# A change to a kernel

A Trainium2 kernel in raw Bass. Each change is traced through the code before it is run; then its result is given, and at the end why.

## The inputs

From the reference program:

~~~python
kernel_name = 'mk_gnn_preln_d1_gnn_r64_b75b6d'
_drawn_inputs = setup_inputs
def setup_inputs(seed: int=0):
    np.random.seed(seed)
    _w = jnp.asarray
    def _rec_inputs():
        import jax
        import jax.numpy as jnp
        _gk = jax.random.key(seed)
        x = -0.000202 + 1 * jax.random.normal(jax.random.fold_in(_gk, 1), (100000, 128), jnp.float32)
        src = jax.random.randint(jax.random.fold_in(_gk, 2), (50000,), 0, 100000, jnp.int32)
        dst = jax.random.randint(jax.random.fold_in(_gk, 3), (50000,), 0, 100000, jnp.int32)
        _o = jnp.argsort(dst, stable=True)
        src = src[_o]
        dst = dst[_o]
        edge_type_4 = jax.random.randint(jax.random.fold_in(_gk, 12), (50000,), 0, 4, jnp.int32)
        return (x, src, dst, edge_type_4)
    x, src, dst, edge_type_4 = _rec_inputs()
    def _L0_gnn_setup():
        import jax, jax.numpy as jnp
        import numpy as np
        N_NODES = 50000
        N_EDGES = 10000
        HIDDEN = 128
        EDGE_TYPES = 4
        key = jax.random.key(seed)
        ks = jax.random.split(key, 12)
        H, T = (HIDDEN, EDGE_TYPES)
        s1 = 1.0 / np.sqrt(2 * H)
        s2 = 1.0 / np.sqrt(H)
        return {'x': jax.random.normal(ks[0], (N_NODES, H), dtype=jnp.float32), 'edge_index': jax.random.randint(ks[1], (2, N_EDGES), 0, N_NODES, dtype=jnp.int64), 'edge_type': jax.random.randint(ks[2], (N_EDGES,), 0, T, dtype=jnp.int64), 'W1': jax.random.uniform(ks[3], (T, 2 * H, H), jnp.float32, -s1, s1), 'b1': jax.random.uniform(ks[4], (T, H), jnp.float32, -s1, s1), 'W2': jax.random.uniform(ks[5], (T, H, H), jnp.float32, -s2, s2), 'b2': jax.random.uniform(ks[6], (T, H), jnp.float32, -s2, s2), 'W_ih': jax.random.uniform(ks[7], (3 * H, H), jnp.float32, -s2, s2), 'W_hh': jax.random.uniform(ks[8], (3 * H, H), jnp.float32, -s2, s2), 'b_ih': jax.random.uniform(ks[9], (3 * H,), jnp.float32, -s2, s2), 'b_hh': jax.random.uniform(ks[10], (3 * H,), jnp.float32, -s2, s2)}
    _L0_gnn_all = _L0_gnn_setup()
    _L0_gnn_in = {k: v for k, v in _L0_gnn_all.items() if k in ('W1', 'b1', 'W2', 'b2', 'W_ih', 'W_hh', 'b_ih', 'b_hh')}
    del _L0_gnn_all
    return {'x': x, 'src': src, 'dst': dst, 'edge_type_4': edge_type_4, 'L0_gnn_W1': _L0_gnn_in['W1'], 'L0_gnn_b1': _L0_gnn_in['b1'], 'L0_gnn_W2': _L0_gnn_in['W2'], 'L0_gnn_b2': _L0_gnn_in['b2'], 'L0_gnn_W_ih': _L0_gnn_in['W_ih'], 'L0_gnn_W_hh': _L0_gnn_in['W_hh'], 'L0_gnn_b_ih': _L0_gnn_in['b_ih'], 'L0_gnn_b_hh': _L0_gnn_in['b_hh']}
def setup_inputs(seed=0):
    import zlib
    import numpy as np
    out = dict(_drawn_inputs(seed))
    spreads = {}
    factors = {'L0_gnn_b1': 27.024, 'L0_gnn_b2': 6.062, 'L0_gnn_b_hh': 4.909, 'L0_gnn_b_ih': 2.683}
    for name, (base, spread) in spreads.items():
        noise = np.random.default_rng([zlib.crc32(name.encode()), seed]).standard_normal(out[name].shape)
        drawn = base * np.exp(spread * noise) if base else spread * noise
        out[name] = jnp.asarray(drawn.astype(out[name].dtype))
    for name, factor in factors.items():
        out[name] = (out[name] * factor).astype(out[name].dtype)
    return out
~~~

## The kernel

This version passes the check below. Parts that the changes do not touch are left out, as marked.

~~~python
from contextlib import ExitStack
import concourse.bass as bass
from concourse import mybir
F32 = mybir.dt.float32
F32R = mybir.dt.float32r
I32 = mybir.dt.int32
ALU = mybir.AluOpType
ACT = mybir.ActivationFunctionType
AX_X = mybir.AxisListType.X
P = 128
D = 128
TYPES = 4
TILES = 4
GROUP = TILES * P
HALF = GROUP // 2
WIN = 64
EPS = 1e-5
RSQRT_SEED = 0x5F3759DF
CAP_TILES = 102
CAP = CAP_TILES * P
UNITS = 2 * CAP_TILES
PITCH = 272
ROW = 2 * D + 1
TAG = 2 * D
UNROLL = 8
HEAD = 64
LAG = 20
AHEAD = 7
MARGIN = 5
PIECES = (32, 16, 8)
FIRST_PIECES = (26, 13)
LONGEST = PIECES[0]
FIRST_HALVES = (0, 2, 1, 4, 3, 6, 5, 7)
VALUE_BITS = 17
KEY_ONE = 1 << 29
PICK_OPS = 22
SPAN = (1 << 12) - 1
WRITE_FROM = 16
WRITE_EVERY = 4
WRITE_HEAD = 112
LIST_HEAD = 128
LN_COLS = 32
LN_ROOTS = 12
VECTOR_ROOTS = 16
def pieces_of(k):
    return FIRST_PIECES if k == 0 else PIECES
def left_writes(job):
    return sum(len(pieces_of(n // TYPES)) for n in range(job % 2, job + 1, 2))
def groups_of(rows):
    return -(-rows // GROUP)
def due(value):
    return not isinstance(value, int) or value > 0
def within(g, count):
    return not isinstance(g, int) or 0 <= g < count
def uses(g, slot, ring, inc):
    return (g - slot) * (inc // ring) + inc
def pipeline(nc, eng, last, loop_end, step, head=HEAD):
    for i in range(0, head):
        step(i, i % UNROLL)
    with nc.Fori(head, loop_end - UNROLL + 1, UNROLL, engines=[eng.engine], hint_back_edge=True) as i:
        for j in range(UNROLL):
            step(i + j, j)
    for i in range(loop_end, last + 1):
        step(i, i % UNROLL)
def gnn_layer(nc, x, edge_rows, dst_cols, dst_flat, types, W1, b1, W2, b2, WihT, WhhT, b_ih, b_hh, out):
    NODES = x.shape[0]
    NG = groups_of(NODES)
    EG = edge_rows.shape[1]
    ECOLS = EG * TILES
    EROWS = ECOLS * P
    SEGMENTS = -(-ECOLS // P)
    BOUNDS = 2 * NG
    BP = BOUNDS // 4
    LAST = NG - 1 + LAG + 2
    LOOP_END = (UNITS - 2) // UNROLL * UNROLL
    JUNK = TYPES * CAP
    WRITES = SEGMENTS * TYPES * 2 * len(PIECES)
    lists = nc.dram_tensor("lists", (JUNK + WRITES * P * LONGEST, 2), I32, kind="Internal").ap()
    DENSE = TYPES * CAP
    MROWS = DENSE + NG * GROUP
    messages = nc.dram_tensor("messages", (MROWS, PITCH), F32, kind="Internal").ap()
    node_sums = nc.dram_tensor("node_sums", (NG * GROUP + P, D), F32, kind="Internal").ap()
    starts_dram = nc.dram_tensor("starts", (P * 16,), I32, kind="Internal").ap()
    ends_types = nc.dram_tensor("ends_types", (ECOLS, 2, P), I32, kind="Internal").ap()
    ctx = ExitStack()
    with ctx:
        def sb(name, shape, dt=F32):
            return ctx.enter_context(nc.sbuf_tensor(name, shape, dt))
        def sem(name):
            return ctx.enter_context(nc.semaphore(name))
# ... lines 91 to 160 left out
        n_xh = sb("n_xh", [P, 4, GROUP])
# ... lines 162 to 174 left out
        n_out = sb("n_out", [P, 4, GROUP])
        def borrow(buffer, at, width):
            return buffer.rearrange("p r w -> p (r w)")[:, at:at + width]
# ... lines 178 to 210 left out
        ROW_COLS = 2 * len(PIECES) * TYPES
# ... lines 212 to 247 left out
        bank = [ctx.enter_context(nc.psum_tensor(f"bank{b}", [P, GROUP], F32)) for b in range(8)]
        BT, BA, BRZ, BHN, BIN, BE0, BE1 = (0, 1), 2, 3, 4, 5, 6, 7
# ... lines 250 to 328 left out
        e_messaged = sem("e_messaged")
        e_high = sem("e_high")
        e_low = sem("e_low")
        n_loaded = [sem(f"n_loaded{s}") for s in range(UNROLL)]
        n_windowed = [sem(f"n_windowed{s}") for s in range(4)]
        n_stored = [sem(f"n_stored{s}") for s in range(4)]
# ... lines 335 to 354 left out
        n_back = sem("n_back")
        n_outed = sem("n_outed")
        N_WEIGHTS = 8
        N_SPLITS = 3
        NODE_TILES = NG * TILES
        LN_LAST = max(UNITS, NG - 1 + LAG - 8)
        LN_END = LN_LAST
        GENERAL_STEP = 16
        CHECK_STEP = 14
        block = ctx.enter_context(nc.Block())
        TAIL = NODES - (NG - 1) * GROUP
        parts = [(k, min(P, TAIL - k * P)) for k in range(TILES) if TAIL > k * P]
        def unit_rows(table, q, pair_):
            two = table[2 * pair_ * CAP:2 * (pair_ + 1) * CAP, :].rearrange("(t c) w -> c t w", t=2)
            return two[bass.ds((q - pair_) * (P // 2), P), :, :]
        def segment_of(q):
            return min(SEGMENTS - 1, -(-(q // 2 + 1 + MARGIN) // (P // TILES)) - 1)
        seg_rows = [min(P, ECOLS - k * P) for k in range(SEGMENTS)]
        @block.sync
        def _(sp):
            def load_segment(k):
                rows = slice(0, seg_rows[k])
                flat = slice(k * P * P, k * P * P + seg_rows[k] * P)
                sp.dma_start(type_rows[rows, k, :], types[0, flat].rearrange("(c p) -> c p", p=P)).then_inc(s_rows[k], 16)
                sp.dma_start(ends[rows, k, 1, :], dst_flat[flat].rearrange("(c p) -> c p", p=P)).then_inc(s_rows[k], 16)
# ... lines 380 to 394 left out
            sp.dma_start(b1_cols[:], b1.rearrange("t p -> p t"), allow_slow_non_contiguous=True).then_inc(s_weights, 16)
            sp.dma_start(b2_two[:], b2.rearrange("(a t) o -> a (t o)", a=1).to_broadcast([P, TYPES * D])
                         ).then_inc(s_weights, 16)
            def load_rows(q, m):
                s = m % UNROLL
                sp.dma_start(rows_now[:, s], unit_rows(lists, q, m % 2)).then_inc(l_loaded[s], 16)
            def wait_listed(k, pair_):
                sp.wait_ge(l_listed[k][pair_], 2 * len(pieces_of(k)) * 16)
            for q in range(2):
                wait_listed(0, q)
                load_rows(q, q)
            for n in range(2):
                sp.dma_start(pairs[:, n, :], dst_flat[n:n + EROWS].rearrange("(p c) -> p c", p=P)
                             ).then_inc(s_pairs, 16)
            def starts_and_general(i):
                if i == 7:
                    sp.wait_ge(s_starts_i, 1)
                    sp.dma_start(starts_dram.rearrange("(p c) -> p c", p=P), starts_i[:]).then_inc(s_starts_out, 16)
                    sp.wait_ge(s_starts_out, 16)
                    for n in range(2):
                        sp.dma_start(starts_two[:, n, :], starts_dram[4 * n:4 * n + 16 * BP]
                                     .rearrange("(p c) -> p c", p=BP)).then_inc(s_starts_two, 16)
                    sp.dma_start(starts[:], starts_dram[0:4 * BOUNDS].rearrange("(a n) -> a n", a=1)
                                 ).then_inc(s_starts, 16)
                if i == GENERAL_STEP:
                    sp.wait_ge(s_general, 1)
                    with sp.If(sp.value_load(general[:], min_val=0, max_val=1) > 0):
                        for k in range(SEGMENTS):
                            sp.dma_start(type_rows[0:seg_rows[k], k, :],
                                         types[0, k * P * P:k * P * P + seg_rows[k] * P].rearrange("(c p) -> c p", p=P)
                                         ).then_inc(g_typed, 16)
                        sp.wait_ge(g_blank, 1)
                        with sp.Fori(0, NODE_TILES) as n:
                            sp.dma_start(node_sums[bass.ds(n * P, P), :], g_zero).then_inc(g_cleared, 16)
                        sp.dma_start(node_sums[NG * GROUP:NG * GROUP + P, :], g_zero).then_inc(g_cleared, 16)
                        sp.wait_ge(g_scattered, 16 * ECOLS)
                        sp.dma_start(g_row_in, node_sums[0:P, :]).then_inc(g_loaded, 16)
                        with sp.Fori(0, NODE_TILES) as n:
                            sp.wait_ge(g_split, n + 1)
                            sp.dma_start(messages[bass.ds(n * P + DENSE, P), 0:ROW],
                                         g_row_out[:, 0:ROW]).then_inc(g_stored, 16)
                            sp.wait_ge(g_stored, 16 * n + 16)
                            sp.dma_start(g_row_in, node_sums[bass.ds(n * P + P, P), :]).then_inc(g_loaded, 16)
                        sp.wait_ge(g_starts, 1)
                    sp.wait_ge(s_starts, 16)
            def step(i, m):
                q, s = i + 2, (m + 2) % UNROLL
                if within(q, UNITS):
                    if isinstance(i, int):
                        if segment_of(q) > segment_of(q - 2):
                            wait_listed(segment_of(q), q % 2)
                        if due(q - 7):
                            sp.wait_ge(e_tagged, q - 7)
                    load_rows(q, m + 2)
                if isinstance(i, int) and i == LIST_HEAD - 1:
                    for k in range(segment_of(q) + 1, SEGMENTS):
                        for pair_ in range(2):
                            wait_listed(k, pair_)
                if isinstance(i, int):
                    starts_and_general(i)
                g, s = i - LAG + 2, (m - LAG + 2) % 4
                if within(g, NG):
                    firsts = nc.values_load_multi_w_load_instructions(
                        starts[0:1, bass.ds(8 * g, 8)], engines=[mybir.EngineType.SP],
                        min_val=0, max_val=MROWS - WIN, skip_runtime_bounds_check_because=
                        "check_inputs flags any start past its list's last window, and general_sums replaces them all")[1]
                    if isinstance(g, int):
                        for q in range(0 if g == 0 else min(g + AHEAD, UNITS), min(g + AHEAD + 1, UNITS)):
                            sp.wait_ge(e_stored[q % UNROLL], uses(q, q % UNROLL, UNROLL, 16))
                    else:
                        q, qs = g + AHEAD, (m - LAG + 2 + AHEAD) % UNROLL
                        sp.wait_ge(e_stored[qs], uses(q, qs, UNROLL, 16))
                    if isinstance(g, int) and due(g - 3):
                        sp.wait_ge(n_summed, g - 3)
                    for half in range(2):
                        for t in range(TYPES):
                            at = t % 2 * WIN
                            if half == 1 and t == 3 and within(g + LAG - 6, UNITS):
                                sp.wait_ge(e_tagged, g + LAG - 6)
                            sp.dma_start(n_win[at:at + WIN, s, 2 * half + t // 2, 0:ROW].bitcast(F32),
                                         messages[bass.ds(firsts[4 * half + t], WIN), 0:ROW]
                                         ).then_inc(n_windowed[s], 16)
# ... lines 477 to 482 left out
        def _(pool):
            G = nc.gpsimd
# ... lines 485 to 497 left out
            def write_half(h):
                job, side = h // 2, h % 2
                k, t = job // TYPES, job % TYPES
                rows = slice(0, seg_rows[k])
                source = (picks_0[rows, t, side, :] if k == 0 else picks[rows, job - TYPES, side, :])
                for z, size in enumerate(pieces_of(k)):
                    at = 2 * (LONGEST - size) if side else 0
                    written = l_listed[k][t // 2] if side else l_left[job % 2]
                    G.indirect_dma_start(lists, bass.IndirectOffsetOnAxis(ap=list_rows[rows, k, z, side, t:t + 1], axis=0),
                                         source[:, at:at + 2 * size], None).then_inc(written, 16)
            def wait_half(h):
                job, side = h // 2, h % 2
                pool.wait_ge(s_pick, PICK_OPS * (job + 1))
                pool.wait_ge(s_rowed, 1 if job < TYPES else SEGMENTS)
                if side:
                    pool.wait_ge(l_left[job % 2], left_writes(job) * 16)
            def gather(q, m, ends_):
                s = m % UNROLL
                for end in ends_:
                    for t in range(2):
                        G.indirect_dma_start(e_x[:, s, 2 * end + t, :], None, x,
                                             bass.IndirectOffsetOnAxis(ap=rows_now[:, s, t, end:end + 1], axis=0)
                                             ).then_inc(e_gathered[s], 16)
            def transfers_may_start(turn):
                pool.wait_ge(l_gated, turn)
                G.tensor_tensor(gate_word[:, 0:1], g_power[0:1, 0:1], g_power[0:1, 0:1], ALU.add).then_inc(l_gated, 1)
# ... lines 524 to 555 left out
            def relative_tags(g, m):
                s = m % 4
                if not within(g, NG):
                    return
                if isinstance(g, int) and g == 0:
                    pool.wait_ge(s_bases, 1)
                pool.wait_ge(n_windowed[s], uses(g, s, 4, 128))
                if due(g - 1):
                    pool.wait_ge(n_seled, g - 1)
                G.tensor_tensor(n_rel[:, s % 2, :].rearrange("p (h k) -> p h k", h=2),
                                n_win[:, s, :, TAG].bitcast(F32).rearrange("p (h k) -> p h k", h=2),
                                base[:, bass.ds(2 * g, 2)].unsqueeze(2).to_broadcast([P, 2, 2]), ALU.add).then_inc(n_reled, 1)
            def inverse_roots(i, m):
                first = i - 5
                if m % 4 != 1 or not within(first, LN_END):
                    return
                if isinstance(first, int) and first < VECTOR_ROOTS:
                    return
                slot = (m - 5) % UNROLL // 4
                made = [0]
                def linked(ins, count=1):
                    made[0] += count
                    ins.then_inc(ln_ops, count)
                    pool.wait_ge(ln_ops, (first - VECTOR_ROOTS) * (LN_ROOTS // 4) + made[0])
                pool.wait_ge(ln_seeded, first + 4)
                for old, new in ((root, root2), (root2, root), (root, None)):
                    linked(G.tensor_tensor(root_t[:], old[:], old[:], ALU.mult))
                    linked(G.tensor_tensor(root_u[:], root_t[:], half_var[:], ALU.mult))
                    linked(G.tensor_tensor(root_t[:], three_halves[:], root_u[:], ALU.subtract), 1 if new is not None else 2)
                    if new is not None:
                        linked(G.tensor_tensor(new[:], root_t[:], old[:], ALU.mult))
                if due(first - 4):
                    pool.wait_ge(e_normed, first - 4)
                if due(first - LAG + 5):
                    pool.wait_ge(n_normed, first - LAG + 5)
                G.tensor_tensor(rstd[:, slot, :], root_t[:], root[:], ALU.mult).then_inc(ln_rooted, 4)
            def half_of(i):
                if not isinstance(i, int) or i < WRITE_FROM or (i - WRITE_FROM) % WRITE_EVERY:
                    return None
                h = 2 * TYPES + (i - WRITE_FROM) // WRITE_EVERY
                return h if h < 2 * TYPES * SEGMENTS else None
            def step(i, m):
                h = half_of(i)
                if within(i, UNITS):
                    pool.wait_ge(l_loaded[m % UNROLL], uses(i, m % UNROLL, UNROLL, 16))
                    if due(i - 7):
                        pool.wait_ge(e_normed, i - 7)
                if h is not None:
                    wait_half(h)
                if m % 4 == 2:
                    relative_tags(i - LAG + 1, m - LAG + 1)
                transfers_may_start(i + 1 + 2 * TYPES)
                if within(i, UNITS):
                    gather(i, m, (0,))
                if m % 4 != 2:
                    relative_tags(i - LAG + 1, m - LAG + 1)
                if within(i, UNITS):
                    gather(i, m, (1,))
                if h is not None:
                    write_half(h)
                inverse_roots(i, m)
                if isinstance(i, int) and i == 3:
                    pool.wait_ge(s_rank_i, 1)
                    pool.wait_ge(s_table, 32)
                    for b in range(4):
                        G.indirect_dma_start(found[:, b].rearrange("p k c -> p (k c)"), None,
                                             ends_types.rearrange("c k p -> c (k p)"),
                                             bass.IndirectOffsetOnAxis(ap=rank_i[:, b:b + 1], axis=0)).then_inc(s_found, 16)
                if isinstance(i, int) and i == GENERAL_STEP:
                    general_sums()
            pipeline(nc, pool, LAST, LOOP_END, step, WRITE_HEAD)
        @block.vector
        def _(dve):
            V = nc.vector
            chain = [0]
            def link(ins):
                chain[0] += 1
                ins.then_inc(s_prep, 1)
                dve.wait_ge(s_prep, chain[0])
# ... lines 635 to 653 left out
            def count_segment(k):
                rows = slice(0, seg_rows[k])
                dve.wait_ge(s_rows[k], 32)
                link(V.tensor_scalar(real[rows, :], ends[rows, k, 1, :], float(NODES), None, ALU.is_lt))
                link(V.scalar_tensor_tensor(out=kind_rows[rows, :], in0=type_rows[rows, k, :], scalar=1.0,
                                            in1=real[rows, :], op0=ALU.add, op1=ALU.mult))
                for t in range(TYPES):
                    ins = V.tensor_scalar(masks[rows, k, t, :], kind_rows[rows, :], float(t + 1), None, ALU.is_equal)
                link(ins)
                V.memset(counted[rows, k, TYPES:], 1.0)
                link(V.tensor_reduce(counted[rows, k, 0:TYPES], masks[rows, k, :, :].bitcast(F32), AX_X, ALU.add))
                V.tensor_copy(counted_r[:, k, :], counted[:, k, :]).then_inc(s_counted, 1)
            def turn_sources():
                dve.wait_ge(s_edges, 16)
                V.tensor_copy(src_f.rearrange("p (g j) -> p g j", j=TILES), edge_cols[:, :, 0:TILES]).then_inc(s_src, 1)
# ... lines 669 to 708 left out
            def pick_job(job):
                k, t = job // TYPES, job % TYPES
                rows = slice(0, seg_rows[k])
                out = (picks_0[rows, t] if k == 0 else picks[rows, job - TYPES]).rearrange("p s (n e) -> p s n e", e=2)
                def after(n):
                    dve.wait_ge(s_pick, PICK_OPS * job + n)
                V.tensor_tensor(pick_in[rows], keys[rows, k].bitcast(F32),
                                masks[rows, k, t, :].bitcast(F32).unsqueeze(1).to_broadcast([seg_rows[k], 2, P]), ALU.mult
                                ).then_inc(s_pick, 1)
                after(1)
                for n in range(LONGEST // 8):
                    cols = slice(8 * n, 8 * n + 8)
                    for side in range(2):
                        if n:
                            after(4 * n - 2 + side)
                            V.match_replace(out=pick_in[rows, side, :], in_to_replace=tops[rows, side, 8 * n - 8:8 * n],
                                            in_values=pick_in[rows, side, :], imm_value=0.0).then_inc(s_pick, 1)
                    for side in range(2):
                        if n:
                            after(4 * n + side)
                        V.max(out=tops[rows, side, cols], in_=pick_in[rows, side, :]).then_inc(s_pick, 1)
                after(15)
                V.tensor_tensor(forward[rows], tops[rows].bitcast(I32),
                                turn_mask[rows].unsqueeze(2).to_broadcast([seg_rows[k], 2, LONGEST]), ALU.bitwise_xor
                                ).then_inc(s_pick, 1)
                after(16)
                V.tensor_tensor(levels[rows], forward[rows],
                                level_mask[rows].unsqueeze(2).to_broadcast([seg_rows[k], 2, LONGEST]), ALU.bitwise_and
                                ).then_inc(s_pick, 1)
                for side in range(2):
                    turned = forward[rows, side, ::-1] if side else forward[rows, side, :]
                    V.tensor_tensor(out[:, side, :, 0], turned, value_mask[rows].to_broadcast([seg_rows[k], LONGEST]),
                                    ALU.bitwise_and).then_inc(s_pick, 1)
                after(17)
                V.tensor_scalar(heights[rows], levels[rows], -1.0 / (1 << VALUE_BITS), far_end[rows, k:k + 1], ALU.mult, ALU.add
                                ).then_inc(s_pick, 1)
                after(20)
                for side in range(2):
                    turned = heights[rows, side, ::-1] if side else heights[rows, side, :]
                    V.tensor_scalar(out[:, side, :, 1], turned, float(NODES - 1), 0.0, ALU.min, ALU.max).then_inc(s_pick, 1)
            def keep_records():
                dve.wait_ge(s_dst, 16)
                V.tensor_copy(dst_f[:], dst_i[:])
                for k in range(2):
                    V.tensor_copy(records[:, :, k:k + 1].rearrange("p (g j) a -> p g (j a)", j=TILES),
                                  edge_cols[:, :, k * TILES:(k + 1) * TILES])
# ... lines 755 to 770 left out
            def prepare_weights():
                dve.wait_ge(s_weights, 16 * N_WEIGHTS)
                dve.wait_ge(s_split, N_SPLITS)
                V.tensor_tensor(whh_lo[:], whh[:], whh_hi[:].bitcast(F32), ALU.subtract)
                V.tensor_tensor(wih_lo[:], wih[:], wih_hi[:].bitcast(F32), ALU.subtract)
                V.tensor_scalar(row_is[:, 0:1], part[:], 0.0, None, ALU.is_equal)
                V.tensor_scalar(row_is[:, 1:2], part[:], 1.0, None, ALU.is_equal)
                link(V.tensor_tensor(b2_lo[:], b2_two[:], b2_hi[:].bitcast(F32), ALU.subtract))
                link(V.tensor_scalar(b2_parts[:], b2_hi[:].bitcast(F32), row_is[:, 0:1], None, ALU.mult))
                V.scalar_tensor_tensor(out=b2_rows[:], in0=b2_lo[:].bitcast(F32), scalar=row_is[:, 1:2],
                                       in1=b2_parts[:], op0=ALU.mult, op1=ALU.add).then_inc(s_edges_ready, 1)
                link(V.tensor_tensor(bsum[:], bih[:], bhh[:], ALU.add))
                V.tensor_scalar(bneg[:], bsum[:], -1.0, None, ALU.mult).then_inc(s_gates_ready, 1)
                V.tensor_scalar(base[:], base_i[:], -1.0, None, ALU.mult).then_inc(s_bases, 1)
            def rank_bounds():
                V.tensor_copy(bound[:], bound_i[:])
                link(V.tensor_copy(bound_line, bound_line_i))
                for k in range(SEGMENTS):
                    rows = slice(0, seg_rows[k])
                    ins = V.tensor_scalar(passed[rows, k, :], bound_line[rows, :], last_f[rows, k:k + 1], None, ALU.is_gt)
                ins.then_inc(s_passed, 1)
                dve.wait_ge(s_ranked, 1)
                link(V.tensor_copy(ranked[:], bank[3][:, 0:4 * (TYPES + 1)].rearrange("p (b t) -> p b t", b=4)))
                V.tensor_scalar(rank_i[:], ranked[:, :, TYPES], float(ECOLS - 1), None, ALU.min).then_inc(s_rank_i, 1)
            def list_totals():
                link(V.tensor_copy(listed[:], bank[3][:, 64:64 + SEGMENTS * TYPES].rearrange("p (k t) -> p k t", k=SEGMENTS)))
                for k in range(1, SEGMENTS):
                    link(V.tensor_tensor(listed[:, k, :], listed[:, k, :], listed[:, k - 1, :], ALU.add))
            def find_starts():
                dve.wait_ge(s_found, 16 * 4)
                link(V.tensor_copy(found_f, found))
                link(V.tensor_tensor(smaller, found_f[:, :, 0], bound[:].unsqueeze(2).to_broadcast([P, 4, P]), ALU.is_lt))
                for t in range(TYPES):
                    link(V.scalar_tensor_tensor(out=mine, in0=found_f[:, :, 1], scalar=float(t), in1=smaller,
                                                op0=ALU.is_equal, op1=ALU.mult))
                    link(V.tensor_reduce(count[:, :, t:t + 1].rearrange("p b a -> p (b a)"), mine, AX_X, ALU.add))
                    link(V.scalar_tensor_tensor(out=starts_f[:, :, t], in0=ranked[:, :, t], scalar=float(t * CAP),
                                                in1=count[:, :, t], op0=ALU.add, op1=ALU.add))
                V.tensor_copy(starts_i[:], starts_f[:].rearrange("p b t -> p (b t)")).then_inc(s_starts_i, 1)
            def check_inputs():
                dve.wait_ge(s_pairs, 32)
                link(V.tensor_tensor(descends, pairs[:, 0, :], pairs[:, 1, :], ALU.is_gt))
                V.tensor_reduce(odd[:, 0:1], descends, AX_X, ALU.add)
                list_totals()
                sizes = sized[:].rearrange("p (k t) -> p k t", k=SEGMENTS)
                for k in range(SEGMENTS - 1):
                    link(V.tensor_scalar(short[:, k, :], listed[:, SEGMENTS - 1, :],
                                         float(P * ((k + 1) * P // TILES - MARGIN)), None, ALU.min))
                link(V.tensor_tensor(short[:], listed[:, 0:SEGMENTS - 1, :], short[:], ALU.is_lt))
                V.tensor_reduce(odd[:, 1:2], short[:].rearrange("p k t -> p (k t)"), AX_X, ALU.add)
                V.tensor_scalar(sizes[:, 0, :], counted[:, 0, 0:TYPES], float(2 * FIRST_PIECES[0]), None, ALU.is_gt)
                link(V.tensor_scalar(sizes[:, 1:, :], counted[:, 1:, 0:TYPES], float(2 * LONGEST), None, ALU.is_gt))
                link(V.tensor_reduce(odd[:, 5:6], sized[:], AX_X, ALU.add))
                V.scalar_tensor_tensor(out=sizes[:, 0, :], in0=counted[:, 0, 0:TYPES], scalar=float(FIRST_PIECES[-1]),
                                       in1=counted[:, 0, 0:TYPES], op0=ALU.is_lt, op1=ALU.mult)
                link(V.scalar_tensor_tensor(out=sizes[:, 1:, :], in0=counted[:, 1:, 0:TYPES], scalar=float(PIECES[-1]),
                                            in1=counted[:, 1:, 0:TYPES], op0=ALU.is_lt, op1=ALU.mult))
                link(V.tensor_reduce(odd[:, 6:7], sized[:], AX_X, ALU.add))
                link(V.tensor_tensor(far_end[:], last_f[:], first_f[:], ALU.subtract))
                link(V.tensor_scalar(far_end[:], far_end[:], float(SPAN), None, ALU.is_gt))
                link(V.tensor_reduce(odd[:, 7:8], far_end[:], AX_X, ALU.add))
                totals = listed[:, SEGMENTS - 1, :]
                link(V.tensor_scalar(odd_some[:, 0:4], totals, float(WIN), None, ALU.is_lt))
                link(V.tensor_scalar(odd_some[:, 4:8], totals, float(CAP - WIN), None, ALU.is_gt))
                link(V.tensor_reduce(odd[:, 2:3], odd_some[:, 0:8], AX_X, ALU.add))
                dve.wait_ge(s_starts_two, 32)
                link(V.tensor_tensor(odd_some[0:BP, :], starts_two[:, 1, :], starts_two[:, 0, :], ALU.subtract))
                link(V.tensor_scalar(odd_some[0:BP, :], odd_some[0:BP, :], float(WIN), None, ALU.is_gt))
                link(V.tensor_reduce(odd[0:BP, 3:4], odd_some[0:BP, :], AX_X, ALU.add))
                link(V.tensor_scalar(limit[:], limit_i[:], float(CAP), float(-WIN), ALU.min, ALU.add))
                limits = limit[:].rearrange("p (b t) -> p b t", t=TYPES)
                late = odd_some[:].rearrange("p (b t) -> p b t", t=TYPES)
                for t in range(TYPES):
                    ins = V.scalar_tensor_tensor(out=late[0:BP, :, t], in0=limits[0:BP, :, t], scalar=float(t * CAP),
                                                 in1=starts_f[0:BP, :, t], op0=ALU.add, op1=ALU.is_lt)
                link(ins)
                link(V.tensor_reduce(odd[0:BP, 4:5], odd_some[0:BP, :], AX_X, ALU.add))
                V.tensor_reduce(odd_sum[:], odd[:], AX_X, ALU.add).then_inc(s_odd, 1)
                dve.wait_ge(s_odd_summed, 1)
                V.tensor_scalar(general[:], bank[BT[0]][0:1, 0:1], 0.5, None, ALU.is_gt).then_inc(s_general, 1)
            def general_sums():
                dve.wait_ge(s_general, 1)
                with dve.If(dve.value_load(general[:], min_val=0, max_val=1) > 0):
# ... lines 854 to 905 left out
                    with dve.Fori(0, NODE_TILES) as n:
# ... lines 907 to 912 left out
                        V.tensor_tensor(g_row_out[:, D:2 * D].bitcast(F32R), g_row_in, g_row_out[:, 0:D],
                                        ALU.subtract).then_inc(g_split, 1)
                    dve.wait_ge(s_starts, 16)
                    windows = starts[:].rearrange("p (b t) -> p b t", t=TYPES)
# ... lines 917 to 919 left out
            def tile_pair_stats(slot, col, rows):
                return V.bn_stats(bn[:, slot, col:col + 2, :].rearrange("p k c -> p (k c)"),
                                  rows.rearrange("p t d -> p d t"))
            def edge_stats(q, m):
                s, r = m % UNROLL, m % 4
                dve.wait_ge(e_gathered[s], uses(q, s, UNROLL, 64))
                for k in range(0, 4, 2):
                    last = tile_pair_stats(s // 4, 8 * r + k, e_x[:, s, k:k + 2, :])
                return last
            def node_stats(g, m, batch_m):
                s, r, slot = m % UNROLL, batch_m % 4, batch_m % UNROLL // 4
                tail = isinstance(g, int) and g == NG - 1
                dve.wait_ge(n_loaded[s], uses(g, s, UNROLL, 16) + (16 * (len(parts) - 1) if tail else 0))
                for k in range(0, TILES, 2):
                    last = tile_pair_stats(slot, 8 * r + 4 + k,
                                           n_x[:, s, k * D:(k + 2) * D].rearrange("p (t d) -> p t d", t=2))
                return last
            def ln_part(i, m, place):
                third = m % 4
                first = i - third - 4
                if third == 3 or not within(first, LN_END):
                    return
                slot = (m - third - 4) % UNROLL // 4
                if (third, place) == (0, 5):
                    dve.wait_ge(n_stats, min(i, LN_LAST) if isinstance(i, int) else i)
                    if due(first):
                        dve.wait_ge(ln_rooted, first)
                    V.tensor_scalar(half_var[:], bn[:, slot, :, 2], 0.5 / D, 0.5 * EPS, ALU.mult, ALU.add
                                    ).then_inc(ln_vared, 4)
                elif (third, place) == (0, 7):
                    dve.wait_ge(ln_vared, first + 4)
                    V.tensor_scalar(root[:].bitcast(I32), half_var[:].bitcast(I32), -0.5, float(RSQRT_SEED - (1 << 22)),
                                    ALU.mult, ALU.add).then_inc(ln_seeded, 4)
                    if isinstance(first, int) and first < VECTOR_ROOTS:
                        dve.wait_ge(ln_seeded, first + 4)
                        for old, new in ((root, root2), (root2, root), (root, None)):
                            link(V.tensor_tensor(root_t[:], old[:], old[:], ALU.mult))
                            link(V.tensor_tensor(root_u[:], root_t[:], half_var[:], ALU.mult))
                            link(V.tensor_scalar(root_t[:], root_u[:], -1.0, 1.5, ALU.mult, ALU.add))
                            if new is not None:
                                link(V.tensor_tensor(new[:], root_t[:], old[:], ALU.mult))
                        if due(first - 4):
                            dve.wait_ge(e_normed, first - 4)
                        V.tensor_tensor(rstd[:, slot, :], root_t[:], root[:], ALU.mult).then_inc(ln_rooted, 4)
                elif (third, place) == (2, 3):
                    dve.wait_ge(ln_rooted, first + 4)
                    V.scalar_tensor_tensor(out=shift[:, slot, :], in0=bn[:, slot, :, 1], scalar=-1.0, in1=rstd[:, slot, :],
                                           op0=ALU.mult, op1=ALU.mult).then_inc(ln_shifted, 4)
            def step(i, m):
                g, s = i - LAG - 2, (m - LAG - 2) % 4
                if within(g, NG):
                    dve.wait_ge(n_back, g + 1)
                    if due(g - 3):
                        dve.wait_ge(n_stored[s], uses(g - 4, s, 4, 16))
                    V.tensor_tensor(n_out[:, s, :], n_xh[:, s, :], bank[BHN][:], ALU.subtract).then_inc(n_outed, 1)
                q, s = i - 10, (m - 10) % UNROLL
                if within(q, UNITS):
                    dve.wait_ge(e_high, q + 1)
                    V.tensor_tensor(e_msg[:, s, :, D:2 * D],
                                    bank[BE1][:, message_part].rearrange("p (t d) -> p t d", t=2),
                                    e_msg[:, s, :, 0:D].bitcast(F32), ALU.subtract).then_inc(e_low, 1)
                ln_part(i, m, 0)
                g, s = i - LAG + 1, (m - LAG + 1) % 4
                if within(g, NG):
                    dve.wait_ge(n_reled, g + 1)
                    if due(g - 1):
                        dve.wait_ge(n_summed, g - 1)
                    for k in range(4):
                        ins = V.tensor_scalar(n_sel[:, s % 2, k, :], iota[:], n_rel[:, s % 2, k:k + 1], None, ALU.is_equal)
                    ins.then_inc(n_seled, 1)
                ln_part(i, m, 1)
                last = None
                if within(i - 1, UNITS):
                    last = edge_stats(i - 1, m - 1)
                g, s = i - LAG, (m - LAG) % 2
                if within(g, NG):
                    dve.wait_ge(n_red, g + 1)
# ... lines 997 to 1001 left out
                ln_part(i, m, 2)
                g, s = i - LAG + 1, (m - LAG + 1) % UNROLL
                if within(g, NG):
                    dve.wait_ge(n_normed, g + 1)
                    V.tensor_tensor(n_xh[:, s % 4, :], n_h[:, s % 2, :], n_x[:, s, :], ALU.add).then_inc(n_xhed, 1)
                ln_part(i, m, 3)
                if within(g, NG):
                    dve.wait_ge(n_hhi, g + 1)
                    V.tensor_tensor(n_h_lo[:, s % 2, :], bank[BT[s % 2]][:], n_h_hi[:, s % 2, :].bitcast(F32),
                                    ALU.subtract).then_inc(n_hlo, 1)
                ln_part(i, m, 4)
                if within(g, NG):
                    dve.wait_ge(n_ahi, g + 1)
                    V.tensor_tensor(n_a_lo[:, s % 2, :], bank[BA][:], n_a_hi[:, s % 2, :].bitcast(F32),
                                    ALU.subtract).then_inc(n_alo, 1)
                if within(i - LAG + 8, NG):
                    last = node_stats(i - LAG + 8, m - LAG + 8, m - 1)
                if last is not None:
                    last.then_inc(n_stats, 1)
                q, s = i - 4, (m - 4) % UNROLL
                if within(q, UNITS):
                    if due(q - 7):
                        dve.wait_ge(e_stored[s], uses(q - 8, s, UNROLL, 16))
                    V.tensor_copy(e_msg[:, s, :, TAG].bitcast(F32), rows_now[:, s, :, 1]).then_inc(e_tagged, 1)
                ln_part(i, m, 5)
                g, s = i - LAG, (m - LAG) % 2
                if within(g, NG):
                    dve.wait_ge(n_ned, g + 1)
                    V.tensor_tensor(n_d[:, s, :], bank[BT[s]][:], n_n[:, s, :], ALU.subtract).then_inc(n_ded, 1)
                ln_part(i, m, 6)
                if within(g, NG):
                    dve.wait_ge(n_zed, g + 1)
                    dve.wait_ge(n_ded, g + 1)
                    if due(g - 1):
                        dve.wait_ge(n_back, g - 1)
                    V.tensor_tensor(n_e[:, s, :], n_d[:, s, :], n_zc[:, s, :], ALU.mult).then_inc(n_eed, 1)
                ln_part(i, m, 7)
                if isinstance(i, int) and i == 0:
                    keep_records()
                    for k in range(1, SEGMENTS):
                        count_segment(k)
                        key_segment(k)
                        row_segment(k)
                for job in jobs_of(i):
                    pick_job(job)
                if isinstance(i, int) and i == 1:
                    rank_bounds()
                if isinstance(i, int) and i == 5:
                    find_starts()
                if isinstance(i, int) and i == CHECK_STEP:
                    check_inputs()
                if isinstance(i, int) and i == GENERAL_STEP:
                    general_sums()
            def jobs_of(i):
                if not isinstance(i, int) or not 1 <= i < CHECK_STEP:
                    return range(0)
                total, steps = TYPES * (SEGMENTS - 1), CHECK_STEP - 1
                return range(TYPES + total * (i - 1) // steps, TYPES + total * i // steps)
            begin()
            turn_sources()
            count_segment(0)
            key_segment(0)
            row_segment(0)
# ... lines 1065 to 1069 left out
        def _(act):
            A = nc.scalar
# ... lines 1072 to 1074 left out
            def wait_norm(i, m):
                third = (m - 7) % 4
                act.wait_ge(ln_shifted, i - 7 - third + 4)
                return (m - 7) % UNROLL // 4, 8 * third
            def normalise_edges(i, m, tiles):
                q, s = i - 7, (m - 7) % UNROLL
                if not within(q, UNITS):
                    return
                slot, col = wait_norm(i, m)
                if 0 in tiles and due(q - 1):
                    act.wait_ge(e_turned, q - 1)
                for k in tiles:
                    last = A.activation(e_h[:, s % 2, k, :], e_x[:, s, k, :], ACT.Relu,
                                        scale=rstd[:, slot, col + k:col + k + 1], bias=shift[:, slot, col + k:col + k + 1])
                if 3 in tiles:
                    last.then_inc(e_normed, 1)
            def normalise_nodes(i, m, tiles):
                g, s = i - LAG + 2, (m - LAG + 2) % UNROLL
                if not within(g, NG):
                    return
                slot, col = wait_norm(i, m)
                if 0 in tiles and isinstance(g, int) and g == 0:
                    act.wait_ge(s_pick, PICK_OPS * SEGMENTS * TYPES)
                if 0 in tiles and due(g - 1):
                    act.wait_ge(n_turned, g - 1)
                    act.wait_ge(n_xhed, g - 1)
# ... lines 1101 to 1107 left out
            def load_x(i, m):
                g, s = i - LAG + 9, (m - LAG + 9) % UNROLL
                if not within(g, NG):
                    return
                if due(g - 7):
                    act.wait_ge(n_xhed, g - 7)
                if isinstance(g, int) and g == NG - 1:
                    for k, rows in parts:
                        act.dma_start(n_x[0:rows, s, k * D:(k + 1) * D],
# ... lines 1117 to 1121 left out
            def store_messages(i, m):
                q, s = i - 10, (m - 10) % UNROLL
                if within(q, UNITS):
                    act.wait_ge(e_low, q + 1)
                    act.dma_start(unit_rows(messages, q, m % 2)[:, :, 0:ROW], e_msg[:, s, :, 0:ROW].bitcast(F32)
                                  ).then_inc(e_stored[s], 16)
            def store_out(i, m):
                g, s = i - LAG - 2, (m - LAG - 2) % 4
                if not within(g, NG):
                    return
                act.wait_ge(n_outed, g + 1)
                if isinstance(g, int) and g == NG - 1:
                    for k, rows in parts:
                        act.dma_start(out[g * GROUP + k * P:g * GROUP + k * P + rows, :],
                                      n_out[0:rows, s, k * D:(k + 1) * D]).then_inc(n_stored[s], 16)
                else:
                    act.dma_start(out[bass.ds(g * GROUP, GROUP), :].rearrange("(k p) d -> p k d", p=P),
                                  n_out[:, s, :].rearrange("p (k d) -> p k d", k=TILES)).then_inc(n_stored[s], 16)
            def step(i, m):
                normalise_edges(i, m, (0, 1))
                g, s = i - LAG, (m - LAG) % 2
                if within(g, NG):
                    act.wait_ge(n_gate_r, g + 1)
                    if due(g - 1):
                        act.wait_ge(n_ted, g - 1)
                    A.activation(n_r[:, s, :], bank[BRZ][:], ACT.Sigmoid, bias=bsum[:, 0:1]).then_inc(n_red, 1)
                store_messages(i, m)
                normalise_edges(i, m, (2, 3))
                q, s = i - 8, (m - 8) % 2
                if within(q, UNITS):
                    act.wait_ge(e_turned, q + 1)
                    if due(q - 1):
                        act.wait_ge(e_hid, q - 1)
                    A.activation(e_ht[:, s, :], bank[BE0][:], ACT.Copy).then_inc(e_evaced, 1)
                g, s = i - LAG + 1, (m - LAG + 1) % 2
                if within(g, NG):
                    act.wait_ge(n_turned, g + 1)
                    if due(g - 1):
                        act.wait_ge(n_gate_z, g - 1)
                    A.activation(n_h_hi[:, s, :], bank[BT[s]][:], ACT.Copy).then_inc(n_hhi, 1)
                normalise_nodes(i, m, (0,))
                if within(g, NG):
                    act.wait_ge(n_summed, g + 1)
                    A.activation(n_a_hi[:, s, :], bank[BA][:], ACT.Copy).then_inc(n_ahi, 1)
                store_out(i, m)
                normalise_nodes(i, m, (1,))
                q, s = i - 9, (m - 9) % 2
                if within(q, UNITS):
                    act.wait_ge(e_hid, q + 1)
                    if due(q - 1):
                        act.wait_ge(e_messaged, q - 1)
                    for t in range(2):
                        cols = slice(t * P, (t + 1) * P)
                        kind = 2 * ((m - 9) % 2) + t
                        last = A.activation(e_r[:, s, cols], bank[BE1][:, cols], ACT.Relu, bias=b1_cols[:, kind:kind + 1])
                    last.then_inc(e_relued, 1)
                g, s = i - LAG, (m - LAG) % 2
                normalise_nodes(i, m, (2,))
                if within(g, NG):
                    act.wait_ge(n_gate_in, g + 1)
                    if due(g - 1):
                        act.wait_ge(n_ded, g - 1)
                    A.activation(n_n[:, s, :], bank[BIN][:], ACT.Tanh, bias=bih[:, 2:3]).then_inc(n_ned, 1)
                load_x(i, m)
                if within(g, NG):
                    act.wait_ge(n_gate_z, g + 1)
                    if due(g - 1):
                        act.wait_ge(n_eed, g - 1)
                    A.activation(n_zc[:, s, :], bank[BRZ][:], ACT.Sigmoid, bias=bneg[:, 1:2],
                                 scale=-1.0).then_inc(n_zed, 1)
                normalise_nodes(i, m, (3,))
                q, s = i - 9, (m - 9) % UNROLL
                if within(q, UNITS):
                    act.wait_ge(e_messaged, q + 1)
                    act.wait_ge(e_tagged, q + 1)
                    A.activation(e_msg[:, s, :, 0:D], bank[BE1][:, message_part].rearrange("p (t d) -> p t d", t=2),
                                 ACT.Copy).then_inc(e_high, 1)
            pipeline(nc, act, LAST, LOOP_END, step)
        @block.tensor
        def _(pe):
            T = nc.tensor
# ... lines 1203 to 1207 left out
            def place_segment(k):
                pe.wait_ge(s_counted, k + 1)
                o = bank[2][0:seg_rows[k], k * TYPES:(k + 1) * TYPES]
                for earlier in range(k):
                    T.matmul(o, ones_r[:, 0:seg_rows[k]], counted_r[:, earlier, 0:TYPES], start=earlier == 0, stop=False)
                T.matmul(o, above_r[:, 0:seg_rows[k]], counted_r[:, k, 0:TYPES], start=k == 0, stop=True).then_inc(s_based, 1)
# ... lines 1214 to 1227 left out
            def product(o, w_hi, w_lo, v_hi, v_lo, start, stop, onto):
                start = start and not onto
                T.matmul(o, w_hi, v_hi, start=start, stop=False, skip_group_check=onto)
                T.matmul(o, w_hi, v_lo, start=False, stop=False, skip_group_check=onto)
                return T.matmul(o, w_lo, v_hi, start=False, stop=stop, skip_group_check=onto)
            def gate(b, row, s, sources, onto=False):
                cols = slice(row * D, (row + 1) * D)
                for n, source in enumerate(sources):
                    w_hi, w_lo, v_hi, v_lo = {"h": (whh_hi, whh_lo, n_h_hi, n_h_lo),
                                              "a": (wih_hi, wih_lo, n_a_hi, n_a_lo)}[source]
                    last = product(bank[b][:], w_hi[:, cols], w_lo[:, cols], v_hi[:, s, :], v_lo[:, s, :],
                                   n == 0, n == len(sources) - 1, onto)
                return last
# ... lines 1241 to 1269 left out
            def step(i, m):
# ... lines 1271 to 1310 left out
                if within(q, UNITS):
                    pe.wait_ge(e_evaced, q + 1)
                    if due(q):
                        pe.wait_ge(e_low, q)
                    for t in range(2):
                        o = bank[BE1][:, t * P:(t + 1) * P]
# ... lines 1317 to 1353 left out
def kernel(**inputs):
# ... lines 1355 to 1381 left out
    args = [nc.dram_tensor(f"in_{name}", a.shape, mybir.dt.from_np(a.dtype), kind="ExternalInput").ap()
            for name, a in arrays.items()]
    out = nc.dram_tensor("out_0", arrays["x"].shape, F32, kind="ExternalOutput").ap()
# ... lines 1385 to 1388 left out
~~~

## The check

Each version is built for the chip and then run in the instruction-level simulator with its race detector on. The run must end, and the outputs must be finite and agree with the reference within bounds. A version can fail by a data race, a semaphore race, a deadlock, NaN or inf, wrong values, a read of memory that it has not written, or a refusal by the build. The simulator fills memory that was never written with NaN and refuses most reads of bytes that still belong to an earlier tile.

## Change 1, to the kernel above

~~~diff
--- before.py
+++ after.py
@@ -35,13 +35,13 @@
 KEY_ONE = 1 << 29
 PICK_OPS = 22
 SPAN = (1 << 12) - 1
-WRITE_FROM = 16
+WRITE_FROM = 20
 WRITE_EVERY = 4
-WRITE_HEAD = 112
+WRITE_HEAD = 120
 LIST_HEAD = 128
 LN_COLS = 32
 LN_ROOTS = 12
-VECTOR_ROOTS = 16
+VECTOR_ROOTS = 8
 def pieces_of(k):
     return FIRST_PIECES if k == 0 else PIECES
 def left_writes(job):
@@ -407,7 +407,7 @@
                 sp.dma_start(pairs[:, n, :], dst_flat[n:n + EROWS].rearrange("(p c) -> p c", p=P)
                              ).then_inc(s_pairs, 16)
             def starts_and_general(i):
-                if i == 7:
+                if i == 9:
                     sp.wait_ge(s_starts_i, 1)
                     sp.dma_start(starts_dram.rearrange("(p c) -> p c", p=P), starts_i[:]).then_inc(s_starts_out, 16)
                     sp.wait_ge(s_starts_out, 16)
@@ -614,7 +614,7 @@
                 if h is not None:
                     write_half(h)
                 inverse_roots(i, m)
-                if isinstance(i, int) and i == 3:
+                if isinstance(i, int) and i == 5:
                     pool.wait_ge(s_rank_i, 1)
                     pool.wait_ge(s_table, 32)
                     for b in range(4):
@@ -789,6 +789,7 @@
                     rows = slice(0, seg_rows[k])
                     ins = V.tensor_scalar(passed[rows, k, :], bound_line[rows, :], last_f[rows, k:k + 1], None, ALU.is_gt)
                 ins.then_inc(s_passed, 1)
+            def take_ranks():
                 dve.wait_ge(s_ranked, 1)
                 link(V.tensor_copy(ranked[:], bank[3][:, 0:4 * (TYPES + 1)].rearrange("p (b t) -> p b t", b=4)))
                 V.tensor_scalar(rank_i[:], ranked[:, :, TYPES], float(ECOLS - 1), None, ALU.min).then_inc(s_rank_i, 1)
@@ -965,19 +966,23 @@
                     dve.wait_ge(ln_rooted, first + 4)
                     V.scalar_tensor_tensor(out=shift[:, slot, :], in0=bn[:, slot, :, 1], scalar=-1.0, in1=rstd[:, slot, :],
                                            op0=ALU.mult, op1=ALU.mult).then_inc(ln_shifted, 4)
-            def step(i, m):
-                g, s = i - LAG - 2, (m - LAG - 2) % 4
-                if within(g, NG):
-                    dve.wait_ge(n_back, g + 1)
-                    if due(g - 3):
-                        dve.wait_ge(n_stored[s], uses(g - 4, s, 4, 16))
-                    V.tensor_tensor(n_out[:, s, :], n_xh[:, s, :], bank[BHN][:], ALU.subtract).then_inc(n_outed, 1)
+            def low_half(i, m):
                 q, s = i - 10, (m - 10) % UNROLL
                 if within(q, UNITS):
                     dve.wait_ge(e_high, q + 1)
                     V.tensor_tensor(e_msg[:, s, :, D:2 * D],
                                     bank[BE1][:, message_part].rearrange("p (t d) -> p t d", t=2),
                                     e_msg[:, s, :, 0:D].bitcast(F32), ALU.subtract).then_inc(e_low, 1)
+            def step(i, m):
+                g, s = i - LAG - 2, (m - LAG - 2) % 4
+                if within(g, NG):
+                    dve.wait_ge(n_back, g + 1)
+                    if due(g - 3):
+                        dve.wait_ge(n_stored[s], uses(g - 4, s, 4, 16))
+                    V.tensor_tensor(n_out[:, s, :], n_xh[:, s, :], bank[BHN][:], ALU.subtract).then_inc(n_outed, 1)
+                in_head = isinstance(i, int) and i < LAG
+                if not in_head:
+                    low_half(i, m)
                 ln_part(i, m, 0)
                 g, s = i - LAG + 1, (m - LAG + 1) % 4
                 if within(g, NG):
@@ -1018,6 +1023,8 @@
                     last = node_stats(i - LAG + 8, m - LAG + 8, m - 1)
                 if last is not None:
                     last.then_inc(n_stats, 1)
+                if in_head:
+                    low_half(i, m)
                 q, s = i - 4, (m - 4) % UNROLL
                 if within(q, UNITS):
                     if due(q - 7):
@@ -1046,7 +1053,9 @@
                     pick_job(job)
                 if isinstance(i, int) and i == 1:
                     rank_bounds()
-                if isinstance(i, int) and i == 5:
+                if isinstance(i, int) and i == 3:
+                    take_ranks()
+                if isinstance(i, int) and i == 7:
                     find_starts()
                 if isinstance(i, int) and i == CHECK_STEP:
                     check_inputs()
~~~

### Trace

1. The diff, hunk by hunk.
 - `WRITE_FROM` 16→20 and `WRITE_HEAD` 112→120: step numbers of the Pool list writes, and Pool's unrolled head.
 - `VECTOR_ROOTS` 16→8: batches 8 and 12 of the inverse root move from Vector to Pool (`root`, `root2`, `root_t`, `root_u`, `rstd`, `ln_ops`, `ln_rooted`).
 - SP: the `s_starts_i` block moves from step 7 to 9.
 - Pool: the `found` gather moves from step 3 to 5.
 - Vector: `rank_bounds` is split. `take_ranks` (bank 3, `ranked`, `rank_i`) runs at step 3, and `find_starts` moves from step 5 to 7.
 - Vector: the `e_low` subtraction becomes `low_half`. For integer `i < LAG` it is called after the statistics instead of near the top (bank 7, `e_msg`, `e_high`, `e_low`).

2. List writes. 50000 edges give 98 groups, so `ECOLS` is 392 and `SEGMENTS` is 4. Halves 8 to 31 remain, which is 24 of them. They fall at i = 20, 24, ..., 112. `half_of` needs an integer i, and a head of 120 covers 112 (a head of 112 would not). `LOOP_END` is 202//8*8 = 200. The loop runs 120, 128, ..., 192, and the tail starts at 200; 120 is a multiple of 8, so `m` stays in phase.

3. Do the later writes starve SP? `segment_of(q)` becomes 1 at q//2+6 > 32, so q = 54, at SP step 52. Pair 1 of segment 1 is halves 12 to 15, at Pool steps 36 to 48. Pool step 48 needs the load of unit 48, which SP issued at step 46. Segment 2 starts at q = 118 (SP step 116) and its last half is at Pool step 80. The final wait is at SP step 127, against Pool step 112. Each producer stands on an earlier step, so no cycle appears.

4. Roots. Pool's batch at first = 8 comes at i = 13. Each batch makes 4+4+4 = 12 counts on `ln_ops` (`2` on the last subtraction). The base is `(first - VECTOR_ROOTS) * (LN_ROOTS // 4)`: 0 for 8, 12 for 12, 24 for 16. The thresholds match.
 Is the shared scratch handed over? Vector's batch 4 ends in `.then_inc(ln_rooted, 4)`, and Vector itself writes `half_var` only after `dve.wait_ge(ln_rooted, first)`. Pool waits `ln_seeded >= 12`, whose chain runs through `ln_vared` and that `ln_rooted >= 8`. This closes. For slot 0 overwritten at first = 8, Pool waits `e_normed >= 4`. The node reader of batch 8 is g = 0 at i = 18, and first = 16 waits `n_normed >= 1`. Closed.

5. Rank chain. Vector step 3 sets `s_rank_i`, Pool step 5 gathers, Vector step 7 waits `s_found >= 64`, and SP step 9 waits `s_starts_i`. Pool step 5 needs SP's load of unit 5 (SP step 3). Vector steps 4 to 7 need gathers up to unit 6; Pool issues unit 6 at step 6 after its step-5 gather. No cycle. `s_passed` is still incremented at step 1, before `take_ranks` waits `s_ranked`; the PE lines between are left out. `list_totals` reads bank 3 at step 14, still after that wait.
 Could `found` and its temporaries share bytes with a buffer filled soon? The borrows are left out. The first node load is ACT step 11, whose `normalise_edges` waits `ln_shifted >= 8`. Vector produces that in step 10, after step 7, so such an alias would be ordered.

6. `low_half`, first trips. At i = 10, q = 0: it waits `e_high >= 1`, which ACT gives at the end of its step 9. ACT step 10 waits `e_low >= 1` in `store_messages`. Between the old place and the new one Vector now meets `edge_stats(9)`, which needs Pool step 9, and later `node_stats`. From i = 12 `node_stats(g = i-12)` needs `n_loaded`, which ACT gives for that g through `load_x` at step i-1. ACT step i-1 needs `e_low >= i-10`, given by Vector step i-1. These close.

7. Do the root waits close? At i = 14 and 18 the place (2, 3) waits `ln_rooted` 12 and 16, from Pool steps 13 and 17. Pool step 17 waits `e_normed >= 10`, from ACT step 16, whose store needs `e_low >= 7`, from Vector step 16. Closed.

8. The last trip of the condition is i = 19, since `LAG` is 20 and `in_head` is `i < LAG`. Here the line `g, s = i - LAG + 1, ...` gives g = 0, and `within(0, NG)` is true with NG = 196. So node work already exists while `low_half` is still late. Vector's order in step 19 is:
 - `n_sel` after `n_reled >= 1`;
 - `edge_stats(18)`;
 - `n_xh` after `dve.wait_ge(n_normed, g + 1)`, that is 1;
 - `dve.wait_ge(n_hhi, g + 1)`, that is 1, then `n_h_lo`;
 - `dve.wait_ge(n_ahi, g + 1)`, that is 1;
 - `node_stats(7)`;
 - only then `low_half(19, m)` with q = 9.

9. Who gives `n_hhi` its first count? It is ACT, in its step 19: `A.activation(n_h_hi[:, s, :], bank[BT[s]][:], ACT.Copy).then_inc(n_hhi, 1)`. Earlier in the same ACT step stands `store_messages(i, m)` with q = 9, which does `act.wait_ge(e_low, q + 1)`, that is `e_low >= 10`. The increments of `e_low` are one per `low_half`; q = 0 to 8 at Vector steps 10 to 18 make 9. The tenth is the call that sits behind the `n_hhi` wait.

10. Can either side slip past? The waits are instructions in each engine's own stream; ACT cannot reach its `n_hhi` activation before the `e_low` wait, nor can Vector reach `low_half` before the `n_hhi` wait. The Trainium skill, in "Trainium Architecture — The Big Picture", says each engine has its own instruction stream and meets the others only through semaphores. No printed line besides `low_half` increments `e_low`, and none besides ACT's copy increments `n_hhi`. In the old order `low_half(q = 9)` stood before the node waits of step 19, needing only `e_high >= 10` from ACT step 18, so no cycle existed.

11. Does something fail before step 19? Steps 10 to 18 have g = i-19 negative, so `n_hhi` and `n_ahi` are not waited on, and steps 6 and 7 found those trips live. The moved subtraction still waits `e_high` before reading bank 7, and PE still waits `e_low` before reusing `BE1`. Nothing there turns into a race.

12. Weighing: the list writes, roots and rank chain close on the printed lines. The cycle at step 19, Vector on `n_hhi >= 1` and ACT on `e_low >= 10`, does not depend on timing or data. The forecast is a hang, with `e_low` stuck at 9 and `n_hhi` at 0, after which the other engines stall on their own waits.

Verdict before the run: it deadlocks (chance of passing: 3 in 100).

### Result

The version deadlocked.

~~~text
DeadlockException: Deadlock detected!
simulate(): machine quiescent with 43 timeline(s) still parked — deadlock:
  core 0 I-13773: parked on SemWait { wait: SyncWait { sync_type: semaphore, id: 234, ant_name: Some("n_hhi"), wait_mode: sem_ge_imm, wait_value: Some(1), wait_reg: None }, receive_overhead_ns: 7 }
  core 0 I-16485: parked on SemWait { wait: SyncWait { sync_type: semaphore, id: 211, ant_name: Some("e_low"), wait_mode: sem_ge_imm, wait_value: Some(10), wait_reg: None }, receive_overhead_ns: 4 }
  core 0 I-20065: parked on SemWait { wait: SyncWait { sync_type: semaphore, id: 211, ant_name: Some("e_low"), wait_mode: sem_ge_imm, wait_value: Some(10), wait_reg: None }, receive_overhead_ns: 29 }
[cut]
~~~

## Trying a fix

Steps 8 to 10 found this: I-13773 is parked on `n_hhi` >= 1, and two instructions on `e_low` >= 10, in a cut message. The limit `i < LAG` is one too high, because g = i - LAG + 1 is already 0 at i = 19. A repair can put that `low_half` early.

~~~diff
--- before.py
+++ after.py
@@ -981,5 +981,5 @@
                         dve.wait_ge(n_stored[s], uses(g - 4, s, 4, 16))
                     V.tensor_tensor(n_out[:, s, :], n_xh[:, s, :], bank[BHN][:], ALU.subtract).then_inc(n_outed, 1)
-                in_head = isinstance(i, int) and i < LAG
+                in_head = isinstance(i, int) and i < LAG - 1
                 if not in_head:
                     low_half(i, m)
~~~

With `i < LAG - 1`, step 19 calls `low_half` for q = 9 before its node waits. It needs `e_high` >= 10 from ACT step 18, whose store needs `e_low` >= 9 from Vector step 18. That late call meets only gathers, `n_loaded` and `ln_rooted`, all from earlier steps. Each q still runs once and in order. What remains is a fault the deadlock hid, likely in left-out PE lines or in borrowed buffers of the moved rank chain; that seems the smaller risk. Chance of passing: 85 in 100.

The patched version passed the check.

The run confirms that the cycle is gone and that the check reports no other fault in this version; it was not run on a chip. The patch cures the fault. It gives up the late place in step 19 alone: steps 10 to 18 still call `low_half` after the statistics. By the printed lines, placing step 19's call directly above the `n_hhi` wait would also break the cycle (not run; the call would then stand behind the `n_normed` wait, whose increment is in left-out lines).

## Why change 1 failed

A wait that comes first in an engine's stream must not need, through another engine's earlier wait, a count that the first engine gives only behind it. Here the order of the Vector and ACT streams in one step decides. The kernel before the change was protected by the early place of the subtraction.

A chip would be harmed: the code fixes the cycle, and the Trainium skill's page on debugging hangs names unsatisfiable semaphore waits as a cause of hangs.

The trace in hindsight. The forecast of a hang was right, and steps 8 to 10 decided it. The result bears out step 11 as far as it goes: nothing was reported before this stop. Step 5 rested partly on left-out borrows and PE lines; the patched version contains the same rank, root and list-write moves and passed, so the check accepts them together, though no run tested any of them alone.

To carry over. When an instruction is moved later within one engine's step under a bound on the step number, test every step of that bound, the last one too: no wait it now stands behind may need, through earlier waits of other engines, the count it gives.
